# A change to a kernel

A Trainium2 kernel in raw Bass. Each change is traced through the code before it is run; then its result is given, and at the end why.

## The inputs

The reference program's inputs, by name, type and shape:

~~~text
x: float32 [1024, 512]
src: int32 [17408]
dst: int32 [17408]
L0_gnn_W_rel1: float32 [512, 512]
L0_gnn_b_rel1: float32 [512]
L0_gnn_W_root1: float32 [512, 512]
L0_gnn_W_lin1: float32 [512, 512]
L0_gnn_b_lin1: float32 [512]
L0_gnn_W_rel2: float32 [512, 512]
L0_gnn_b_rel2: float32 [512]
L0_gnn_W_root2: float32 [512, 512]
L0_gnn_W_lin2: float32 [512, 512]
L0_gnn_b_lin2: float32 [512]
L0_mix_ln1_s: float32 [2, 512]
L0_mix_ln1_b: float32 [2, 512]
L0_mix_Wq: float32 [2, 512, 512]
L0_mix_bq: float32 [2, 512]
L0_mix_Wk: float32 [2, 512, 512]
L0_mix_bk: float32 [2, 512]
L0_mix_Wv: float32 [2, 512, 512]
L0_mix_bv: float32 [2, 512]
L0_mix_Wo: float32 [2, 512, 512]
L0_mix_bo: float32 [2, 512]
L0_mix_proj: float32 [2, 256, 64]
L0_mix_ln2_s: float32 [2, 512]
L0_mix_ln2_b: float32 [2, 512]
L0_mix_W1: float32 [2, 512, 2048]
L0_mix_b1: float32 [2, 2048]
L0_mix_W2: float32 [2, 2048, 512]
L0_mix_b2: float32 [2, 512]
L0_ffn_router_w: float32 [512, 8]
L0_ffn_w1: float32 [8, 512, 32]
L0_ffn_b1: float32 [8, 32]
L0_ffn_w2: float32 [8, 32, 512]
L0_ffn_b2: float32 [8, 512]
L0_ffn_gamma: float32 [8, 512]
L0_ffn_beta: float32 [8, 512]
~~~

## The kernel

This version passes the check below. Parts that the changes do not touch are left out, as marked.

~~~python
import concourse.bass as bass
from concourse import mybir
from contextlib import ExitStack
N, D, P = 1024, 512, 128
NT, KT = N // P, D // P
H = 2
NH, DH, M = 8, 64, 256
# ... lines 8 to 15 stand in the diff
LAYERS = 2
EPS_LN, EPS_MOE, EPS_K = 1e-5, 1e-6, 1e-4
DN = float(DH) ** -0.25
SLOTS, PIECES = 4, 2
MIX_SLOTS = 4 + 2 * FC
# ... lines 21 to 23 left out
BANKS = 4
f32, f32r = mybir.dt.float32, mybir.dt.float32r
bf16, f16, i32, u32 = mybir.dt.bfloat16, mybir.dt.float16, mybir.dt.int32, mybir.dt.uint32
RMAX = bass.bass_isa.ReduceOp.max
ALU, ACT, AX = mybir.AluOpType, mybir.ActivationFunctionType, mybir.AxisListType
def numbered(names):
    return {name: i for i, name in enumerate(names)}
STEPS = NH // 2 * (NT // 2)
def by_halves(product):
    return [(*product, m, h) for h in range(H) for m in range(KT)]
def normed_product(turned, product, ahead):
    blocks = by_halves(product)
    turns = [[(turned, h, k) for k in range(KT)] for h in range(H)]
    return turns[0] + blocks[:ahead] + turns[1] + blocks[ahead:]
F0_ORDER = normed_product("n2", ("f", 0), KT - 2)
# ... lines 39 to 50 stand in the diff
def attention_order():
    for g in range(STEPS + 2):
        pair, s = divmod(g, NT // 2)
# ... lines 54 to 68 left out
def ring_v_attention():
    for what, g in attention_order():
        if what == "ddk":
            yield from ddk_jobs(*ddk_ahead(g))
            if g == 0:
# ... lines 74 to 80 stand in the diff
    + ddk_jobs(0)
    + [("turned", 1), ("norm", 2), ("turned", 2), ("norm", 3)]
    + list(ring_v_attention())
# ... lines 84 to 86 left out
NV = len(MIX_V)
assert all(len(jobs) % BANKS == 0 for jobs in A_JOBS) and NV % BANKS == 0
MIX_SPLIT = numbered([n for n in A_JOBS[1] if n[0] in ("n1", "n2", "f")])
NS = len(MIX_SPLIT)
# ... lines 91 to 100 left out
EXPERT_V = numbered(
    ["logits"]
    + [("hot", h) for h in range(H)]
    + [("mask", q, m, h) for h in range(H) for q in range(2) for m in range(2)]
# ... lines 105 to 111 stand in the diff
        sb = lambda name, shape, dt=f32: ctx.enter_context(nc.sbuf_tensor(name, shape, dt))
        ident = sb("ident", [P, P])
        iota8 = sb("iota8", [P, 2 * EXP])
# ... lines 115 to 132 left out
        nkall = sb("nkall", [P, NH // 2, 2])
        kbias = sb("kbias", [P, NH // 2, 2, NT])
        qmax = sb("qmax", [P, 2, 2, 2])
# ... lines 136 to 146 stand in the diff
        KB = 1024
# ... lines 148 to 154 stand in the diff
        arena = sb("arena", [P, (top - offs["slots"]) // 4])
        at = lambda name, shape, dt, region, skip=0: nc.alloc_sbuf_tensor_at(name, shape, dt, offset=offs[region] + skip)
        Whi = at("w_hi", [P, SLOTS, KT, 512], f32r, "slots")
# ... lines 158 to 160 left out
        hT = at("ht_hi", [P, KT, N], f32r, "ht"), at("ht_lo", [P, KT, N], f32r, "ht", 16 * KB)
# ... lines 162 to 171 left out
        work = at("work", [P, 4, 512], f32, "work")
# ... lines 173 to 176 left out
        fT = [(at("f0_hi", [P, KT, N], f32r, "q"), at("f0_lo", [P, KT, N], f32r, "k")),
              (at("f1_hi", [P, KT, N], f32r, "v"), at("f1_lo", [P, KT, N], f32r, "v", 16 * KB))]
        xt_hi = [at(f"xt_hi{n}", [P, KT // 2, N], f32r, "slots", 24 * KB + 32 * KB * n) for n in range(2)]
        xt_lo = at("xt_lo", [P, KT, N], f32r, "nat")
# ... lines 181 to 198 stand in the diff
        h1 = at("h1", [P, 2, N], f32, "q")
        small_sb = at("small_sb", [3 * SET, 2, D], f32, "slots")
        small_hi = at("small_hi", [3 * SET, 2, D], f32r, "slots", 4 * KB)
# ... lines 202 to 224 left out
        psA = ctx.enter_context(nc.psum_tensor("ps_a", [P, BANKS, 512], f32))
        psV = ctx.enter_context(nc.psum_tensor("ps_v", [P, BANKS, 512], f32))
        a_full, a_empty = sem("a_full"), sem("a_empty")
        v_full, v_empty = sem("v_full"), sem("v_empty")
        consts_in, par_in, ends_in, iota_in, ident_in, again_in = (sem(s) for s in
# ... lines 230 to 232 left out
        xt_stored, xt_in, xt_high = sem("xt_stored"), sem("xt_in"), sem("xt_high")
        w_in = [sem("w_in0"), sem("w_in1")]
        w_split = sem("w_split")
        staged, split = sem("staged"), sem("split")
        sq_high, sq_split, sq_summed, mask_ready = sem("sq_high"), sem("sq_split"), sem("sq_summed"), sem("mask_ready")
        sq_ready, hi_ready, proj_split = sem("sq_ready"), sem("hi_ready"), sem("proj_split")
        normed = sem("normed")
        var_ready, eps_added, rstd_ready = sem("var_ready"), sem("eps_added"), sem("rstd_ready")
        kmax_ready, kall_ready, kbias_ready = sem("kmax_ready"), sem("kall_ready"), sem("kbias_ready")
        expk_done, vsum_added = sem("expk_done"), sem("vsum_added")
        qbias_ready = sem("qbias_ready")
# ... lines 244 to 256 stand in the diff
        router_ready, logit_copied, scale_ready = sem("router_ready"), sem("logit_copied"), sem("scale_ready")
        shifted = sem("shifted")
        rows_in, moe_in = sem("rows_in"), sem("moe_in")
        w_high, high, p_high = sem("w_high"), sem("high"), sem("p_high")
        held = sem("held")
        stats_done, x_normed, nkall_done = sem("stats_done"), sem("x_normed"), sem("nkall_done")
        qmax_done, rden_done, ends_done = sem("qmax_done"), sem("rden_done"), sem("ends_done")
        XT = H * KT
        A_BASE, V_BASE, S_BASE = sum(map(len, A_JOBS)), LAYERS * NV, LAYERS * NS
# ... lines 266 to 269 left out
        GV = V_BASE
# ... lines 271 to 277 left out
        W_GNN = LAYERS * MIX_SLOTS
        def free(i):
            return i + 1
        def done(i):
            return i + (1 + BANKS)
        def hold(engine):
            engine.sem_inc(held, 1)
        def nodes(t):
# ... lines 286 to 294 stand in the diff
        @block.sync
        def _(sp):
            for t in range(1, NT, 2):
                sp.dma_start(nat[:, t, :], x[t * P:(t + 1) * P, :]).then_inc(x_in[t // 4], 16)
                if t == 3:
                    sp.dma_start(ident[:], ident_c).then_inc(ident_in, 16)
            for j in range(PIECES):
                sp.dma_start(stage[:, j, :], wstream[0, j]).then_inc(w_in[j], 16)
            sp.dma_start(ends_i[:], ends_c).then_inc(ends_in, 16)
            sp.dma_start(group_no[:], group_c.partition_broadcast(P)).then_inc(ends_in, 16)
# ... lines 305 to 310 stand in the diff
                for j in range(PIECES):
                    sp.wait_ge(w_split, s * PIECES + (j - 1))
                    sp.dma_start(stage[:, j, :], wstream[s, j]).then_inc(w_in[j], 16)
            load(1)
            load(2)
            sp.wait_ge(a_empty, done(A_JOBS[0][XT_ORDER[-1]]))
# ... lines 317 to 326 left out
        def _(pe):
            def mm3(ps, left, right, first, last):
                nc.tensor.matmul(ps, left[0], right[0], start=first, stop=False)
                nc.tensor.matmul(ps, left[0], right[1], start=False, stop=False)
                return nc.tensor.matmul(ps, left[1], right[0], start=False, stop=last)
            def part(tensors, k, columns):
                return tensors[0][:, k, columns], tensors[1][:, k, columns]
            def weight(slot, k, columns=slice(0, 512)):
                return Whi[:, slot, k, columns], Wlo[:, slot, k, columns]
# ... lines 336 to 338 left out
            def bank_v(i, base=0):
                pe.wait_ge(v_empty, base + free(i))
                return psV[:, i % BANKS, :]
            def turn(ps, sources, full):
                for n, source in enumerate(sources):
                    last = nc.tensor.transpose(ps[:, nodes(n)], source, ident[:])
                last.then_inc(full, 1)
# ... lines 346 to 349 left out
            def into_nat(w, left, t, ps):
                for k in range(KT):
                    last = mm3(ps, part(left, k, nodes(t)), w(k), k == 0, k == KT - 1)
                return last
            def slot_of(n):
                return lambda k, columns=slice(0, 512): weight(n, k, columns)
            pe.wait_ge(ident_in, 16)
            def mix_layer(L):
                MIX_A, a0, v0, s0 = A_JOBS[L], A_OFF[L], L * NV, L * NS
                def bank(ring, name):
                    return bank_a(MIX_A[name], a0) if ring == "a" else bank_v(MIX_V[name], v0)
# ... lines 361 to 403 left out
                                                        start=i == 0, stop=i == 1)
                            if n == 1:
                                last.then_inc(full, 1)
# ... lines 407 to 412 stand in the diff
                for t in range(NT):
                    need_split(("n1", t // 4, KT - 1))
                    into_nat(slot, hT, t, bank("v", ("v", t))).then_inc(v_full, 1)
# ... lines 416 to 484 left out
                for kind, c in FFN_ORDER:
                    slot = weight_slot((kind, c))
                    if kind == "f":
                        for name in by_halves(("f", c)) if c else F0_ORDER[KT:]:
                            if name[0] == "n2":
                                turn_normed(name)
                                continue
# ... lines 492 to 535 stand in the diff
                w0 = L * (GNN_SLOTS * PIECES)
                pe.wait_ge(w_split, w0 + (W_GNN + 2) * PIECES)
                for h in range(H):
# ... lines 539 to 644 left out
        def _(act):
# ... lines 646 to 660 left out
            def high_weight(s, slot):
                for j in range(PIECES):
                    act.wait_ge(w_in[j], s * 16 + 16)
                    nc.scalar.activation(Whi[:, slot, 2 * j:2 * j + 2, :].rearrange("p a b -> p (a b)"), stage[:, j, :],
                                         ACT.Copy).then_inc(w_high, 1)
            high_weight(0, SLOT_OF["v"])
            load_parameters(0)
            def mix_layer(L):
                MIX_A, a0, s0, v0 = A_JOBS[L], A_OFF[L], L * NS, L * NV
# ... lines 670 to 675 stand in the diff
                def out(name, func, **how):
                    evacuate(MIX_A[name], MIX_SPLIT[name], a0, s0, func, **how)
                def column(n):
                    return col_sb[:, n:n + 1]
                for name in N1_ORDER:
                    k = name[2]
                    out(name, ACT.Identity, scale=column(k), bias=column(4 + k))
                    if L == 0 and name == N1_ORDER[KT - 1]:
                        high_weight(1, SLOT_OF["k"])
                        act.wait_ge(rstd_x_ready, 1)
                        for t in range(NT):
                            nc.scalar.activation(Xm[:, t, :], nat[:, t, :], ACT.Identity, scale=rstd_x[:, t:t + 1],
                                                 bias=shift_x[:, t:t + 1]).then_inc(x_normed, 1)
# ... lines 689 to 695 left out
                def exp_k(pair, first, last):
                    act.wait_ge(kbias_ready, L * (NH // 2) + (pair + 1))
                    for n in range(first, last):
                        j, t = divmod(n, NT)
                        nc.scalar.activation(expk[pair % 2][:, j, t, :], expk[pair % 2][:, j, t, :], ACT.Exp, scale=DN,
                                             bias=kbias[:, pair, j, t:t + 1]).then_inc(expk_done, 1)
                for n, name in enumerate(QK_ORDER):
# ... lines 703 to 711 left out
                    nc.scalar.activation(sq[:, n % 2, :], psA[:, i % BANKS, :], ACT.Square,
                                         bias=bias).then_inc(sq_ready, 1)
# ... lines 714 to 720 left out
                for g in range(STEPS):
                    pair, s = divmod(g, NT // 2)
                    for j in range(2):
# ... lines 724 to 727 left out
                        for n in range(2):
                            last = nc.scalar.activation(work[:, j, M * n:M * (n + 1)],
                                                        psA[:, i % BANKS, M * n:M * (n + 1)], ACT.Exp, scale=DN,
                                                        bias=qbias[:, g % 4, j, n:n + 1])
                        last.then_inc(a_empty, 1)
                        part_ = 2 * ((s + 2) % 4) + j
                        if part_ < 6 and NT // 2 <= g + 2 <= STEPS + 1 and g + 2 < 4 * (NH // 2):
                            exp_k((g + 2) // 4, (2 * NT * part_ + 5) // 6, (2 * NT * (part_ + 1) + 5) // 6)
                for h in range(H):
                    for k in range(KT):
# ... lines 738 to 778 stand in the diff
                    evacuate(GA + n, SP_G + n, L * 16, L * 16, ACT.Identity, True, bias=gbias(L, n % KT))
                if L < LAYERS - 1:
                    for n in range(H * KT):
                        evacuate(GA + 8 + n, SP_G + 8 + n, L * 16, L * 16, ACT.Relu, True, bias=gbias(L, 4 + n % KT))
            act.dma_start(small_sb[:], small).then_inc(moe_in, 16)
            act.dma_start(repl[:], repl_c).then_inc(moe_in, 16)
            act.dma_start(w2_sb[:], w2).then_inc(moe_in, 16)
            def hidden(h):
                for m in range(2):
                    i = MA_H[h] + m
                    act.wait_ge(a_full, i + 1)
                    nc.scalar.activation(h1[:, m, half(h)], psA[:, i % BANKS, :], ACT.Relu,
                                         bias=b1_sb[:, m:m + 1]).then_inc(a_empty, 1)
# ... lines 792 to 811 left out
        def _(pool):
# ... lines 813 to 853 left out
            nc.gpsimd.tensor_tensor(shift_x[:], mv[:, 0:NT, 0], rstd_x[:], ALU.mult).then_inc(p_chain, 1)
            pool.wait_ge(p_chain, 4)
            nc.gpsimd.tensor_scalar(shift_x[:], shift_x[:], -1.0, None, ALU.mult).then_inc(rstd_x_ready, 1)
            pool.wait_ge(split, done(MIX_SPLIT[N1_ORDER[KT - 1]]))
# ... lines 858 to 883 stand in the diff
                MIX_A, a0, v0 = A_JOBS[L], A_OFF[L], L * NV
                w_base = L * MIX_SLOTS
                NEXT_SLOTS = [SLOT_OF[n] for n in W_NAMES[:3]] if L == 0 else [0, 1, 2]
                def load(n, last_user):
                    ring, name = last_user
                    if ring == "a":
                        pool.wait_ge(a_full, a0 + (MIX_A[name] + 1))
                    else:
                        pool.wait_ge(v_full, v0 + (MIX_V[name] + 1))
                    split_weight(w_base + n, SLOT_OF[W_NAMES[n]] if n < 12 else NEXT_SLOTS[n - 12])
                for t in range(1, NT):
# ... lines 895 to 897 left out
                    nc.gpsimd.tensor_tensor(vsum[:], V[:, 0, :, :] if t == 1 else vsum[:], V[:, t, :, :],
                                            ALU.add).then_inc(vsum_added, 1)
                for pair in range(NH // 2):
                    pool.wait_ge(kmax_ready, L * (NH // 2) + (pair + 1))
                    hold(pool)
                    nc.gpsimd.partition_all_reduce(kall[:, pair, :], kmax1[:, pair, :], P, RMAX).then_inc(kall_ready, 1)
# ... lines 904 to 909 stand in the diff
                load(6, ("a", ("ddq", STEPS - 1, 1)))
                load(7, ("v", ("wo", NT - 1)))
                for n, (kind, c) in zip(range(8, 15), [FFN_ORDER[i] for i in (0, 1, 2, 3, *LATE_USERS[L])]):
# ... lines 913 to 958 left out
        def _(dve):
# ... lines 960 to 979 left out
            def split_block(n, base, hi, lo, after=None):
                dve.wait_ge(a_empty, after)
                nc.vector.tensor_copy(hi, work[:, n % 4, :]).then_inc(high, 1)
                dve.wait_ge(high, base + (n + 1))
                nc.vector.tensor_tensor(lo, work[:, n % 4, :], hi.bitcast(f32), ALU.subtract).then_inc(split, 1)
            steps = [0]
            def then(instruction):
# ... lines 987 to 997 stand in the diff
                for j in range(PIECES):
                    whole = slice(2 * j, 2 * j + 2)
                    hi, lo = (w[:, slot, whole, :].rearrange("p a b -> p (a b)") for w in (Whi, Wlo))
                    dve.wait_ge(w_high, s * PIECES + (j + 1))
                    nc.vector.tensor_tensor(lo, stage[:, j, :], hi.bitcast(f32), ALU.subtract).then_inc(w_split, 1)
# ... lines 1003 to 1009 left out
            def mix_layer(L):
                MIX_A, a0, v0, s0 = A_JOBS[L], A_OFF[L], L * NV, L * NS
# ... lines 1012 to 1033 left out
                for t in range(NT):
                    ps = job("v", t)
                    nc.vector.tensor_tensor(V[:, t, :, 1:1 + P], ps.rearrange("p (h d) -> p h d", d=P),
                                            rows_sb[:, 0, :].rearrange("p (h d) -> p h d", d=P), ALU.add).then_inc(v_empty, 1)
                    if t == 2:
                        for k in range(KT):
                            split_t(("n1", 1, k), hT, k, 1)
# ... lines 1041 to 1052 stand in the diff
                    dve.wait_ge(sq_ready, L * len(QK_ORDER) + (n + 1))
                    nc.vector.tensor_copy(sq_hi[:, n % 2, :], sq[:, n % 2, :]).then_inc(sq_high, 1)
                    dve.wait_ge(sq_high, L * len(QK_ORDER) + (n + 1))
                    nc.vector.tensor_tensor(sq_lo[:, n % 2, :], sq[:, n % 2, :], sq_hi[:, n % 2, :].bitcast(f32),
                                            ALU.subtract).then_inc(sq_split, 1)
# ... lines 1058 to 1065 left out
                def low_parts(n):
                    which, m, h = QK_ORDER[n]
                    i, dest = MIX_A[QK_ORDER[n]], qS if which == "q" else kS
                    column = 8 + 4 * (which == "k") + m
# ... lines 1070 to 1154 left out
                def onto_residual(name, t):
                    ps = job(*name)
                    nc.vector.tensor_tensor(Xm[:, t, :], ps, Xm[:, t, :], ALU.add).then_inc(v_empty, 1)
                def final_residual(name, t, n):
                    onto_residual(name, t)
                    dve.wait_ge(v_empty, v0 + done(MIX_V[name]))
# ... lines 1161 to 1167 stand in the diff
                    if t == NT - 3:
                        for name in F0_ORDER[:KT]:
                            split_t(name, hT, name[2], 0)
                normalise_half(residual, nat, normed, 1, L * 4, LN_MIX)
                for kind, c in FFN_ORDER:
                    if kind == "f":
                        for name in by_halves(("f", c)) if c else F0_ORDER[KT:]:
                            if name[0] == "n2":
# ... lines 1176 to 1181 stand in the diff
                        for t in range(NT):
                            if c == 0:
                                last = nc.vector.tensor_tensor(Xm[:, t, :], Xm[:, t, :], rows_sb[:, 1, :], ALU.add)
                                last.then_inc(*((rows_used, 1) if t == NT - 1 else (row_added, 1)))
# ... lines 1186 to 1204 stand in the diff
                nc.vector.tensor_copy(Pr[0][:, t, :], psV[:, i % BANKS, :]).then_inc(p_high, 1)
# ... lines 1206 to 1231 stand in the diff
                def split_stage(stage_):
                    for h in range(H):
                        dve.wait_ge(a_full, L * 16 + (GA + 8 * stage_ + KT * (h + 1)))
# ... lines 1235 to 1345 left out
def kernel(**inputs):
# ... lines 1347 to 1360 left out
        for kind, c in FFN_ORDER:
# ... lines 1362 to 1375 left out
    data = {
# ... lines 1377 to 1379 left out
        "cols": np.stack([np.concatenate([columns(m(n)[l]) for n in ("ln1_s", "ln1_b", "bq", "bk", "ln2_s", "ln2_b", "b1")],
                                         axis=1) for l in range(LAYERS)]),
# ... lines 1382 to 1386 left out
        "lin_row_c": g("b_lin2"),
        "high_c": np.tile(np.repeat([[1, 0], [0, 1], [1, 0], [1, 0]], EXP, axis=0), (3, 1)).astype(np.float32),
        "w2": e("w2").reshape(2, P, D).transpose(1, 0, 2),
# ... lines 1390 to 1404 stand in the diff
~~~

## The check

Each version is built for the chip and then run in the instruction-level simulator with its race detector on. The run must end, and the outputs must be finite and agree with the reference within bounds. A version can fail by a data race, a semaphore race, a deadlock, NaN or inf, wrong values, a read of memory that it has not written, or a refusal by the build. The simulator fills memory that was never written with NaN and refuses most reads of bytes that still belong to an earlier tile.

## Change 1, to the kernel above

~~~diff
--- before.py
+++ after.py
@@ -8,8 +8,9 @@
 MT = M // P
 E_TOT = 2 * 8192 + 1024
 EC = E_TOT // P
-GC = 4
-EG = EC // GC
+WIN, NW = 64, N // 64
+FIXED, LOOPED = 8, 2
+FIELD = 256
 EXP, EF = 8, 32
 SET = 32
 FC = 4
@@ -39,12 +40,30 @@
 N1_ORDER = [("n1", h, k) for h in range(H) for k in range(KT)]
 QK_ORDER = by_halves(("k",)) + by_halves(("q",))
 XT_ORDER = [("xt", h, k) for h in range(H) for k in range(KT)]
+FFN_ORDER = [("f", 0), ("f", 1), ("g", 0), ("f", 2), ("g", 1), ("f", 3), ("g", 2), ("g", 3)]
+def ffn_blocks(kind, c):
+    return by_halves(("f", c)) if kind == "f" else [("g", c, t) for t in range(NT)]
+BLOCK_NO = numbered([block for product in FFN_ORDER for block in ffn_blocks(*product)])
+BAND = len(BLOCK_NO) // (NW // LAYERS) - 1
+def window_behind(block):
+    n, place = divmod(BLOCK_NO[block], BAND)
+    return n if place == BAND - 1 and n < NW // LAYERS else None
+def hot_part(block):
+    n, place = divmod(BLOCK_NO[block], BAND)
+    return (n, place - 1) if 1 <= place <= 4 and n < NW // LAYERS else None
+def ffn_ring_a():
+    yield from F0_ORDER[:KT]
+    for kind, c in FFN_ORDER:
+        for block in F0_ORDER[KT:] if (kind, c) == ("f", 0) else ffn_blocks(kind, c):
+            if block[0] != "g":
+                yield block
+            if block[0] != "n2" and window_behind(block) is not None:
+                yield "win", window_behind(block)
 LATER_A = (
     QK_ORDER
     + [("ddq", g, j) for g in range(STEPS) for j in range(2)]
     + [("o", h, k) for h in range(H) for k in range(KT)]
-    + F0_ORDER
-    + [block for c in range(1, FC) for block in by_halves(("f", c))]
+    + list(ffn_ring_a())
 )
 A_JOBS = [numbered(N1_ORDER + (XT_ORDER if L == 0 else []) + LATER_A) for L in range(LAYERS)]
 A_OFF = [0, len(A_JOBS[0])]
@@ -74,7 +93,6 @@
                 yield "turned", 3
         elif what != "ddq":
             yield from ((what, g, j) for j in range(2))
-FFN_ORDER = [("f", 0), ("f", 1), ("g", 0), ("f", 2), ("g", 1), ("f", 3), ("g", 2), ("g", 3)]
 MIX_V = numbered(
     [("v", t) for t in range(NT)]
     + [("norm", 0), ("turned", 0), ("norm", 1)]
@@ -105,7 +123,7 @@
     + list(expert_order())
 )
 def build(nc, x, ends_c, wstream, cols, rows, projt, gcols, b1col, small, w2, ident_c, headmask_c,
-          repl_c, iota_c, group_c, iota8_c, high_c, lin_row_c, xt_d, out):
+          repl_c, iota_c, group_c, window_c, iota8_c, high_c, lin_row_c, xt_d, adj_d, out):
     ctx = ExitStack()
     with ctx:
         sem = lambda name: ctx.enter_context(nc.semaphore(name))
@@ -136,11 +154,11 @@
         qbias = sb("qbias", [P, 4, 2, 2])
         rden = sb("rden", [P, 2, 2, 2])
         eps_k = sb("eps_k", [P, 1])
-        span_p = sb("span_p", [P, 2, NT])
-        span = sb("span", [P, 2, NT])
-        bound = sb("bound", [P, 5, NT])
-        bound_i = sb("bound_i", [P, 5, NT], i32)
-        most_b = sb("most_b", [P, 2, NT])
+        span = sb("span", [P, 2])
+        bound = sb("bound", [P, 4])
+        bound_i = sb("bound_i", [P, 1], i32)
+        window_no = sb("window_no", [P, 2])
+        most_b = sb("most_b", [P, NW])
         most_p = sb("most_p", [P, 1])
         most = sb("most", [P, 1])
         most_i = sb("most_i", [P, 1], i32)
@@ -148,7 +166,7 @@
         offs, top = {}, (nc.sbuf_base + 31) // 32 * 32
         for name, size in [("slots", 64 * KB), ("stage", 8 * KB), ("xm", 16 * KB), ("ht", 32 * KB), ("q", 16 * KB),
                            ("k", 16 * KB), ("v", 16 * KB + 256), ("nat", 16 * KB), ("work", 8 * KB), ("rows", 6 * KB + 32),
-                           ("ctx", 2 * KB + 32), ("proj", 2 * KB)]:
+                           ("ctx", 2 * KB + 32), ("proj", 2 * KB), ("hots", 14 * KB + 128)]:
             offs[name] = top
             top += size
         assert top <= nc.sbuf_usable_end
@@ -181,18 +199,23 @@
         x_again = [at(f"x_again{h}", [P, NT // 2, D], f32, "slots", 24 * KB + 32 * KB * h) for h in range(2)]
         adj = at("adj", [P, NT, N], f32, "q")
         Pr = at("p_hi", [P, NT, D], f32r, "v"), at("p_lo", [P, NT, D], f32r, "v", 16 * KB)
-        ends_i = at("ends_i", [P, 2, EC], i32, "q")
-        ends_again = at("ends_again", [P, 2, EC], i32, "ctx")
-        ends_f = at("ends_f", [P, 2, EC], f32, "proj")
-        block_i = at("block_i", [P, EC], i32, "q", 2 * EC * 4)
-        block_f = at("block_f", [P, EC], f32, "q", 3 * EC * 4)
-        group_no = at("group_no", [P, 2, EC], f32, "q", 4 * EC * 4)
-        spans = at("spans", [P, 2, NT, EC], f32, "q", 6 * EC * 4)
-        hot_src = at("hot_src", [P, GC, N], bf16, "work")
-        iota = at("iota", [P, N], f16, "rows")
-        hot_dst = at("hot_dst", [P, GC, P], bf16, "rows", 2 * KB)
-        zeros = at("zeros", [P, P], bf16, "rows", 3 * KB)
-        adj_nat = [at("adj_nat0", [P, 512], f32, "ctx"), at("adj_nat1", [P, 512], f32, "rows", 3 * KB + 256)]
+        hot_key = at("hot_key", [P, FIXED, 512], bf16, "hots")
+        hot_low = at("hot_low", [P, FIXED, P], bf16, "hots", 8 * KB)
+        more_key = at("more_key", [P, LOOPED, 512], bf16, "hots", 10 * KB)
+        more_low = at("more_low", [P, LOOPED, P], bf16, "hots", 12 * KB)
+        key = at("key", [P, FIELD + LOOPED + FIXED], f32, "hots", 12 * KB + 512)
+        low_src = at("low_src", [P, FIELD + LOOPED + FIXED], f16, "hots", 13 * KB + 576)
+        key_win = at("key_win", [P, FIXED], f32, "hots", 14 * KB + 96)
+        low_win = at("low_win", [P, FIXED], f16, "hots", 14 * KB + 64)
+        iota = at("iota", [P, 512], f16, "rows", 4 * KB)
+        adj_win = [at("adj_win0", [P, NT, WIN], f32, "ctx"), at("adj_win1", [P, NT, WIN], f32, "proj")]
+        ends_i = at("ends_i", [P, 2, EC], i32, "hots")
+        group_no = at("group_no", [P, 2, EC], f32, "hots", 2 * KB)
+        part_i = at("part_i", [P, EC], i32, "hots", 4 * KB)
+        part_f = at("part_f", [P, EC], f32, "hots", 5 * KB)
+        block_p = at("block_p", [P, 2, EC], f32, "hots", 6 * KB)
+        block_all = at("block_all", [P, 2, EC], f32, "hots", 8 * KB)
+        reached = at("reached", [P, 2, EC], f32, "hots", 10 * KB)
         lin_row = at("lin_row", [P, D], f32, "rows")
         lin_sum = at("lin_sum", [P, 2, D], f32, "rows", 2 * KB)
         Xf = at("xf", [P, NT, D], f32, "k")
@@ -244,13 +267,12 @@
         rows_used, row_added, x_added, o_high = sem("rows_used"), sem("row_added"), sem("x_added"), sem("o_high")
         v_chain = sem("v_chain")
         p_chain = sem("p_chain")
-        hot_ready, hot_used = sem("hot_ready"), sem("hot_used")
-        bound_step = sem("bound_step")
+        hot_ready = sem("hot_ready")
         span_ready, span_all, bounds_ready = sem("span_ready"), sem("span_all"), sem("bounds_ready")
+        more_ready = [sem(f"more_ready{w}") for w in range(NW)]
+        more_used = [sem(f"more_used{w}") for w in range(NW)]
         most_ready, most_all, most_loaded = sem("most_ready"), sem("most_all"), sem("most_loaded")
-        zeros_ready = sem("zeros_ready")
-        adj_full, adj_copied, adj_turned, adj_done = (sem(s) for s in
-            ("adj_full", "adj_copied", "adj_turned", "adj_done"))
+        adj_stored, adj_in = sem("adj_stored"), sem("adj_in")
         gate_in, gate_exp = sem("gate_in"), sem("gate_exp")
         hots_ready, relu_done, summed, stored = sem("hots_ready"), sem("relu_done"), sem("summed"), sem("stored")
         small_step, lin_row_in = sem("small_step"), sem("lin_row_in")
@@ -286,9 +308,9 @@
             return slice(t * P, (t + 1) * P)
         def half(h):
             return slice(h * 512, (h + 1) * 512)
-        def group_bounds(engine, b):
-            load = lambda n, least, most: engine.value_load(bound_i[0:1, n, bass.ds(b, 1)], min_val=least, max_val=most)
-            return load(0, 0, EG - 1), load(1, 1, EG), load(4, 0, (NT + 1) * EG)
+        def window_bounds(engine, w):
+            packed = engine.value_load(bound_i[w:w + 1, 0:1], min_val=0, max_val=(1 << 24) - 1)
+            return (packed >> 8) & (FIELD - 1), packed & (FIELD - 1), packed >> 16
         def expert_done(engine, *name):
             engine.wait_ge(v_empty, done(MV + EXPERT_V[name if len(name) > 1 else name[0]]))
         block = ctx.enter_context(nc.Block())
@@ -305,6 +327,7 @@
             sp.dma_start(headmask[:], headmask_c).then_inc(consts_in, 16)
             sp.dma_start(gcol_sb[:], gcols).then_inc(consts_in, 16)
             sp.dma_start(b1_sb[:], b1col).then_inc(consts_in, 16)
+            sp.dma_start(window_no[:], window_c).then_inc(ends_in, 16)
             sp.dma_start(iota8[:], iota8_c).then_inc(consts_in, 16)
             sp.dma_start(high_rows[:], high_c).then_inc(consts_in, 16)
             def load(s):
@@ -407,6 +430,23 @@
                 def ddk(pair, tiles=range(NT // 2)):
                     for s in tiles:
                         scores(kS, pair, s, [bank("v", ("ddk", pair, s, j)) for j in range(2)], v_full)
+                def count_window(block):
+                    n = window_behind(block)
+                    if n is None:
+                        return
+                    w = L * (NW // LAYERS) + n
+                    ps = bank("a", ("win", n))
+                    pe.wait_ge(hot_ready, w + 1)
+                    first, end, offset = window_bounds(pe, w)
+                    for c in range(FIXED - 1):
+                        nc.tensor.matmul(ps, hot_low[:, c, :], hot_key[:, c, :], start=c == 0, stop=False)
+                    with pe.Fori(first + FIXED, end, LOOPED) as c:
+                        pe.wait_ge(more_ready[w], c + offset + LOOPED)
+                        for i in range(LOOPED):
+                            last = nc.tensor.matmul(ps, more_low[:, i, :], more_key[:, i, :], start=False, stop=False)
+                        last.then_inc(more_used[w], LOOPED)
+                    nc.tensor.matmul(ps, hot_low[:, FIXED - 1, :], hot_key[:, FIXED - 1, :], start=False,
+                                     stop=True).then_inc(a_full, 1)
                 for name in N1_ORDER[:KT]:
                     turn_normed(name)
                 slot = weight_slot("v")
@@ -492,44 +532,19 @@
                             _, _, m, h = name
                             need_split(("n2", h, KT - 1))
                             into_t(slot, hT, m, h, bank("a", name)).then_inc(a_full, 1)
+                            count_window(name)
                     else:
                         need_split(("f", c, KT - 1, H - 1))
                         for t in range(NT):
                             into_nat(slot, fT[c % 2], t, bank("v", ("g", c, t))).then_inc(v_full, 1)
+                            count_window(("g", c, t))
             for L in range(LAYERS):
                 mix_layer(L)
-            pe.wait_ge(a_empty, done(A_BASE - 1))
-            pe.wait_ge(bounds_ready, 1)
-            pe.wait_ge(zeros_ready, 1)
-            pe.wait_ge(iota_in, 16)
-            for b in range(NT):
-                first, end, base = group_bounds(pe, b)
-                pe.wait_ge(adj_copied, b + 1)
-                for s in range(2):
-                    nc.tensor.matmul(psA[:, s, :], zeros[:], iota[:, half(s)], start=True, stop=False)
-                with pe.Fori(first, end) as c:
-                    for u in range(2):
-                        pe.wait_ge(hot_ready, (c + base) * 2 + (u + 1))
-                        for chunk in (2 * u, 2 * u + 1):
-                            for s in range(2):
-                                last = nc.tensor.matmul(psA[:, s, :], hot_dst[:, chunk, :], hot_src[:, chunk, half(s)],
-                                                        start=False, stop=False)
-                        last.then_inc(hot_used, 1)
-                for s in range(2):
-                    last = nc.tensor.matmul(psA[:, s, :], zeros[:], iota[:, half(s)], start=False, stop=True)
-                last.then_inc(adj_full, 1)
-                if b == 0:
-                    pe.wait_ge(xt_in, 32)
-                    pe.wait_ge(w_split, (W_GNN + 1) * PIECES)
-                ps = bank_v(GV + b)
-                for k in range(KT):
-                    last = mm3(ps, part(hT, k, nodes(b)), weight(0, k), k == 0, k == KT - 1)
-                last.then_inc(v_full, 1)
-                pe.wait_ge(adj_copied, b + 2)
-                pe.wait_ge(adj_done, b * 2 + 2)
-                for s in range(2):
-                    turn(psA[:, 2 + s, :], [adj_nat[s][:, nodes(n)] for n in range(4)], adj_turned)
-            pe.wait_ge(adj_done, 2 * NT + 2)
+            pe.wait_ge(xt_in, 32)
+            pe.wait_ge(w_split, (W_GNN + 1) * PIECES)
+            for t in range(NT):
+                into_nat(slot_of(0), hT, t, bank_v(GV + t)).then_inc(v_full, 1)
+            pe.wait_ge(adj_in, 32)
             pe.wait_ge(most_loaded, 1)
             largest = pe.value_load(most_i[0:1, 0:1], min_val=0, max_val=E_TOT)
             for L in range(LAYERS):
@@ -670,6 +685,7 @@
                 if L >= 1:
                     act.wait_ge(a_empty, a0 + BANKS)
                     act.wait_ge(rows_used, L)
+                    act.wait_ge(adj_stored, 16 * L * (NW // LAYERS))
                     act.wait_ge(v_empty, v0 + 1)
                     load_parameters(L)
                 act.wait_ge(par_in, L * 32 + 32)
@@ -738,41 +754,41 @@
                         i = MIX_A[("o", h, k)]
                         act.wait_ge(a_full, a0 + (i + 1))
                         nc.scalar.activation(hT[0][:, k, half(h)], psA[:, i % BANKS, :], ACT.Copy).then_inc(o_high, 1)
-                for c in range(FC):
-                    for name in by_halves(("f", c)) if c else F0_ORDER:
-                        if name[0] == "n2":
-                            k = name[2]
-                            out(name, ACT.Identity, scale=column(16 + k), bias=column(20 + k))
-                        else:
-                            out(name, ACT.Gelu_apprx_tanh, bias=column(24 + 4 * c + name[2]))
+                act.wait_ge(v_empty, v0 + done(MIX_V[("wo", 0)]))
+                act.dma_start(iota[:], iota_c.partition_broadcast(P)).then_inc(iota_in, 16)
+                def take_window(n):
+                    w, i = L * (NW // LAYERS) + n, MIX_A[("win", n)]
+                    act.wait_ge(a_full, a0 + (i + 1))
+                    if w >= 2:
+                        act.wait_ge(adj_stored, 16 * (w - 1))
+                    nc.scalar.activation(adj_win[w % 2][:].rearrange("p a b -> p (a b)"), psA[:, i % BANKS, :], ACT.Copy,
+                                         accum_out=most_b[:, w:w + 1]).then_inc(a_empty, 1)
+                    act.wait_ge(a_empty, a0 + done(i))
+                    act.dma_start(adj_d[:, :, w * WIN:(w + 1) * WIN], adj_win[w % 2][:]).then_inc(adj_stored, 16)
+                for name in ffn_ring_a():
+                    if name[0] == "n2":
+                        k = name[2]
+                        out(name, ACT.Identity, scale=column(16 + k), bias=column(20 + k))
+                    elif name[0] == "win":
+                        take_window(name[1])
+                    else:
+                        out(name, ACT.Gelu_apprx_tanh, bias=column(24 + 4 * name[1] + name[2]))
+                        if L == LAYERS - 1 and name == ("f", FC - 1, KT - 1, H - 1):
+                            act.wait_ge(xt_stored, 48)
+                            for i in range(2):
+                                act.dma_start(hT[i][:].bitcast(f32), xt_d[i]).then_inc(xt_in, 16)
             for L in range(LAYERS):
                 mix_layer(L)
             def gbias(L, n):
                 return gcol_sb[:, L * 8 + n:L * 8 + n + 1]
-            act.wait_ge(rows_used, LAYERS)
-            act.dma_start(iota[:], iota_c.partition_broadcast(P)).then_inc(iota_in, 16)
-            act.dma_start(ends_again[:], ends_c).then_inc(ends_in, 16)
-            act.wait_ge(a_full, A_BASE)
-            act.wait_ge(xt_stored, 48)
-            for i in range(2):
-                act.dma_start(hT[i][:].bitcast(f32), xt_d[i]).then_inc(xt_in, 16)
+            act.wait_ge(v_full, V_BASE - NT)
+            act.wait_ge(adj_stored, 16 * NW)
+            for h in range(H):
+                act.dma_start(adj[:, :, half(h)], adj_d[:, :, half(h)]).then_inc(adj_in, 16)
             act.wait_ge(v_full, V_BASE)
             for t in range(NT):
                 act.dma_start(x_again[t // 4][:, t % 4, :], x[t * P:(t + 1) * P, :]).then_inc(again_in, 16)
-            act.sem_inc(adj_copied, 1)
-            act.sem_inc(adj_done, 2)
-            with act.Fori(0, NT) as b:
-                act.wait_ge(adj_full, b + 1)
-                hold(act)
-                for s in range(2):
-                    last = nc.scalar.activation(adj_nat[s][:], psA[:, s, :], ACT.Copy,
-                                                accum_out=most_b[:, s, bass.ds(b, 1)])
-                last.then_inc(adj_copied, 1)
-                for s in range(2):
-                    act.wait_ge(adj_turned, b * 2 + (s + 1))
-                    hold(act)
-                    nc.scalar.activation(adj[:, 4 * s:4 * s + 4, bass.ts(b, P)],
-                                         psA[:, 2 + s, :].rearrange("p (a b) -> p a b", b=P), ACT.Copy).then_inc(adj_done, 1)
+            act.wait_ge(rows_used, LAYERS)
             act.dma_start(lin_row[:], lin_row_c.partition_broadcast(P)).then_inc(lin_row_in, 16)
             for L in range(LAYERS):
                 for n in range(H * KT):
@@ -858,26 +874,6 @@
             low_weight(1, SLOT_OF["k"])
             pool.wait_ge(split, done(MIX_SPLIT[N1_ORDER[-1]]))
             split_weight(2, SLOT_OF["q"])
-            pool.wait_ge(span_ready, 1)
-            nc.gpsimd.partition_all_reduce(span[:].rearrange("p a b -> p (a b)"), span_p[:].rearrange("p a b -> p (a b)"),
-                                           P, RMAX).then_inc(span_all, 1)
-            pool.wait_ge(span_all, 1)
-            bound_steps = [0]
-            def then(instruction):
-                bound_steps[0] += 1
-                instruction.then_inc(bound_step, 1)
-                pool.wait_ge(bound_step, bound_steps[0])
-            first_, end_, count_, before_, base_ = (bound[:, n, :] for n in range(5))
-            nc.gpsimd.tensor_scalar(end_, span[:, 0, :], 1.0, None, ALU.max)
-            then(nc.gpsimd.tensor_scalar(count_, span[:, 0, :], 1.0, float(EG), ALU.min, ALU.mult))
-            then(nc.gpsimd.tensor_tensor(first_, count_, span[:, 1, :], ALU.subtract))
-            nc.gpsimd.memset(before_[:, 0:1], 0.0)
-            then(nc.gpsimd.tensor_tensor(count_, end_, first_, ALU.subtract))
-            for b in range(NT - 1):
-                then(nc.gpsimd.tensor_tensor(before_[:, b + 1:b + 2], before_[:, b:b + 1], count_[:, b:b + 1], ALU.add))
-            then(nc.gpsimd.tensor_tensor(base_, before_, first_, ALU.subtract))
-            then(nc.gpsimd.tensor_scalar(base_, base_, float(EG), None, ALU.add))
-            nc.gpsimd.tensor_copy(bound_i[:], bound[:]).then_inc(bounds_ready, 1)
             pool.wait_ge(xt_stored, 48)
             LATE_USERS = [(5, 6, 4), (4, 5, 6)]
             def mix_layer(L):
@@ -904,6 +900,10 @@
                     if pair == 0:
                         load(3, ("a", QK_ORDER[-1]))
                 load(4, ("a", QK_ORDER[-1]))
+                if L == 0:
+                    pool.wait_ge(span_ready, 1)
+                    nc.gpsimd.partition_all_reduce(block_all[:].rearrange("p a b -> p (a b)"),
+                                                   block_p[:].rearrange("p a b -> p (a b)"), P, RMAX).then_inc(span_all, 1)
                 both_halves(L * 4, LN_MIX)
                 pool.wait_ge(split, L * NS + done(MIX_SPLIT[("n2", H - 1, KT - 1)]))
                 load(5, ("a", ("ddq", STEPS - 1, 1)))
@@ -987,11 +987,6 @@
                 steps[0] += 1
                 instruction.then_inc(v_chain, 1)
                 dve.wait_ge(v_chain, steps[0])
-            def block_spans(r):
-                for b in range(NT):
-                    last = nc.vector.scalar_tensor_tensor(out=spans[:, r, b, :], in0=block_f[:], scalar=float(b),
-                                                          in1=group_no[:, r, :], op0=ALU.is_equal, op1=ALU.mult)
-                return last
             residual = lambda t: Xm[:, t, :]
             loaded = lambda t: nat[:, t, :]
             def low_weight(s, slot):
@@ -1041,12 +1036,6 @@
                     if L == 0 and t in (4, 6):
                         split_residual(t // 2 - 2)
                 if L == 0:
-                    dve.wait_ge(ends_in, 32)
-                    then(nc.vector.tensor_scalar(block_i[:], ends_i[:, 1, :], 7, None, ALU.arith_shift_right))
-                    then(nc.vector.tensor_copy(block_f[:], block_i[:]))
-                    block_spans(0)
-                    then(block_spans(1))
-                    nc.vector.tensor_reduce(span_p[:], spans[:], axis=AX.X, op=ALU.max).then_inc(span_ready, 1)
                     dve.wait_ge(consts_in, 80)
                     nc.vector.tensor_copy(headmask_r[:], headmask[:]).then_inc(mask_ready, 1)
                 def split_squares(n):
@@ -1161,7 +1150,80 @@
                     statistics(residual, [t])
                     if t % 4 == 3:
                         aggregate(half_tiles(t // 4), L * 4 + (n + t // 4 + 1))
+                def blocks():
+                    dve.wait_ge(ends_in, 48)
+                    then(nc.vector.tensor_scalar(part_i[:], ends_i[:, 1, :], 6, None, ALU.arith_shift_right))
+                    then(nc.vector.tensor_copy(block_p[:, 0, :], part_i[:]))
+                    nc.vector.tensor_scalar(block_p[:, 1, :], block_p[:, 0, :], -1.0, None, ALU.mult).then_inc(span_ready, 1)
+                def keys():
+                    nc.vector.memset(key[:], -1.0)
+                    then(nc.vector.memset(low_src[:], 0.0))
+                    then(nc.vector.tensor_copy(key[:, 0:EC], ends_i[:, 1, :]))
+                    then(nc.vector.scalar_tensor_tensor(out=key[:, 0:EC], in0=block_p[:, 0, :], scalar=float(7 * WIN),
+                                                        in1=key[:, 0:EC], op0=ALU.mult, op1=ALU.add))
+                    then(nc.vector.tensor_scalar(part_i[:], ends_i[:, 0, :], 7, None, ALU.arith_shift_right))
+                    then(nc.vector.tensor_copy(part_f[:], part_i[:]))
+                    then(nc.vector.scalar_tensor_tensor(out=key[:, 0:EC], in0=part_f[:], scalar=float(WIN), in1=key[:, 0:EC],
+                                                        op0=ALU.mult, op1=ALU.add))
+                    then(nc.vector.tensor_scalar(part_i[:], ends_i[:, 0, :], P - 1, None, ALU.bitwise_and))
+                    then(nc.vector.tensor_copy(low_src[:, 0:EC], part_i[:]))
+                def bounds():
+                    dve.wait_ge(span_all, 1)
+                    for r in range(2):
+                        last = nc.vector.scalar_tensor_tensor(out=reached[:, r, :], in0=block_all[:, r, :],
+                                                              scalar=window_no[:, r:r + 1], in1=group_no[:, r, :],
+                                                              op0=ALU.is_ge, op1=ALU.mult)
+                    then(last)
+                    then(nc.vector.tensor_reduce(span[:], reached[:], axis=AX.X, op=ALU.max))
+                    first_, end_, packed_ = (bound[:, n:n + 1] for n in range(3))
+                    then(nc.vector.tensor_scalar(first_, span[:, 0:1], -1.0, float(EC), ALU.mult, ALU.add))
+                    then(nc.vector.tensor_scalar(end_, first_, float(FIXED + 1), None, ALU.add))
+                    then(nc.vector.tensor_tensor(end_, end_, span[:, 1:2], ALU.max))
+                    then(nc.vector.tensor_scalar(packed_, first_, float(256 - 65536), float((FIELD - FIXED) * 65536), ALU.mult, ALU.add))
+                    then(nc.vector.tensor_tensor(packed_, packed_, end_, ALU.add))
+                    then(nc.vector.tensor_copy(bound_i[:], packed_))
+                    for w in range(NW):
+                        dve.sem_inc(more_ready[w], FIELD)
+                        dve.sem_inc(more_used[w], FIELD)
+                    dve.sem_inc(bounds_ready, 1)
+                def one_hots(block):
+                    if hot_part(block) is None:
+                        return
+                    n, part = hot_part(block)
+                    w = L * (NW // LAYERS) + n
+                    if part == 0:
+                        if w == 0:
+                            bounds()
+                        if n == 0:
+                            dve.wait_ge(iota_in, 16 * (L + 1))
+                        if n:
+                            dve.wait_ge(a_full, a0 + (MIX_A[("win", n - 1)] + 1))
+                        bounds_of[0] = window_bounds(dve, w)
+                        first = bounds_of[0][0]
+                        nc.vector.tensor_scalar(key_win[:], key[:, bass.ds(first, FIXED)], float(-8 * WIN * w), None, ALU.add)
+                        then(nc.vector.tensor_copy(low_win[:], low_src[:, bass.ds(first, FIXED)]))
+                        nc.vector.tensor_tensor(hot_low[:], iota[:, 0:P].unsqueeze(1).to_broadcast([P, FIXED, P]),
+                                                low_win[:].unsqueeze(2).to_broadcast([P, FIXED, P]), ALU.is_equal)
+                    elif part < 3:
+                        for c in range(4 * part - 4, 4 * part):
+                            last = nc.vector.tensor_scalar(hot_key[:, c, :], iota[:], key_win[:, c:c + 1], None, ALU.is_equal)
+                        if part == 2:
+                            last.then_inc(hot_ready, 1)
+                    else:
+                        first, end, offset = bounds_of[0]
+                        with dve.Fori(first + FIXED, end, LOOPED) as c:
+                            dve.wait_ge(more_used[w], c + offset)
+                            nc.vector.tensor_tensor(more_low[:], iota[:, 0:P].unsqueeze(1).to_broadcast([P, LOOPED, P]),
+                                                    low_src[:, bass.ds(c, LOOPED)].unsqueeze(2).to_broadcast([P, LOOPED, P]),
+                                                    ALU.is_equal)
+                            for i in range(LOOPED):
+                                last = nc.vector.tensor_scalar(more_key[:, i, :], iota[:], key[:, bass.ds(c + i, 1)],
+                                                               float(-8 * WIN * w), ALU.subtract, ALU.is_equal)
+                            last.then_inc(more_ready[w], LOOPED)
+                bounds_of = [None]
                 for t in range(NT):
+                    if L == 0 and t in (1, 2):
+                        (blocks if t == 1 else keys)()
                     final_residual(("wo", t), t, LN_MIX)
                     if t == 4:
                         normalise_half(residual, nat, normed, 0, L * 4, LN_MIX)
@@ -1176,6 +1238,7 @@
                                 split_t(name, hT, name[2], 1)
                             else:
                                 split_t(name, fT[c % 2], *name[2:])
+                                one_hots(name)
                     else:
                         if c:
                             dve.wait_ge(v_empty, v0 + done(MIX_V[("g", c - 1, NT - 1)]))
@@ -1186,19 +1249,15 @@
                                 dve.wait_ge(*((rows_used, L + 1) if t == NT - 1 else (row_added, L * (NT - 1) + t + 1)))
                             if c < FC - 1 or L == LAYERS - 1:
                                 onto_residual(("g", c, t), t)
+                                one_hots(("g", c, t))
                                 continue
                             final_residual(("g", c, t), t, LN_MIX + 2)
                             if t == 5:
                                 normalise_half(residual, nat1, normed, 0, L * 4, LN_MIX + 2)
             for L in range(LAYERS):
                 mix_layer(L)
-            nc.vector.memset(zeros[:], 0.0).then_inc(zeros_ready, 1)
-            dve.wait_ge(ends_in, 48)
-            then(nc.vector.tensor_copy(ends_f[:], ends_again[:]))
-            dve.wait_ge(iota_in, 16)
-            dve.wait_ge(bounds_ready, 1)
-            dve.sem_inc(hot_ready, 2 * EG)
-            dve.sem_inc(hot_used, 2 * EG + 2)
+            dve.wait_ge(a_empty, done(A_BASE - 1))
+            nc.vector.tensor_reduce(most_p[:], most_b[:], axis=AX.X, op=ALU.max).then_inc(most_ready, 1)
             def take_p(t, i, base, p_base):
                 dve.wait_ge(v_full, base + (i + 1))
                 hold(dve)
@@ -1206,26 +1265,8 @@
                 dve.wait_ge(p_high, p_base)
                 nc.vector.tensor_tensor(Pr[1][:, t, :], psV[:, i % BANKS, :], Pr[0][:, t, :].bitcast(f32),
                                         ALU.subtract).then_inc(v_empty, 1)
-            def one_hots(b):
-                first, end, base = group_bounds(dve, b)
-                with dve.Fori(first, end) as c:
-                    for u in range(2):
-                        dve.wait_ge(hot_used, (c + base) * 2 + (u + 1))
-                        for chunk in (2 * u, 2 * u + 1):
-                            edge = c * GC + chunk
-                            nc.vector.tensor_scalar(hot_dst[:, chunk, :], iota[:, bass.ts(b, P)],
-                                                    ends_f[:, 1, bass.ds(edge, 1)], None, ALU.is_equal)
-                            last = nc.vector.tensor_scalar(hot_src[:, chunk, :], iota[:],
-                                                           ends_f[:, 0, bass.ds(edge, 1)], None, ALU.is_equal)
-                        last.then_inc(hot_ready, 1)
-            one_hots(0)
-            for b in range(1, NT):
-                one_hots(b)
-                take_p(b - 1, GV + b - 1, 0, b)
-            take_p(NT - 1, GV + NT - 1, 0, NT)
-            dve.wait_ge(adj_copied, NT + 1)
-            nc.vector.tensor_reduce(most_p[:], most_b[:].rearrange("p a b -> p (a b)"), axis=AX.X,
-                                    op=ALU.max).then_inc(most_ready, 1)
+            for t in range(NT):
+                take_p(t, GV + t, 0, t + 1)
             dve.wait_ge(most_all, 1)
             nc.vector.tensor_copy(most_i[:], most[:]).then_inc(most_loaded, 1)
             for L in range(LAYERS):
@@ -1390,15 +1431,17 @@
         "ident_c": np.eye(P, dtype=np.float32),
         "headmask_c": (2 * np.arange(KT)[:, None] + np.arange(P)[:, None, None] // DH == np.arange(NH)).astype(np.float32),
         "repl_c": (hidden // EF == np.arange(2 * SET)[:, None] % SET).astype(np.float32),
-        "iota_c": np.arange(N, dtype=np.float16),
-        "group_c": np.stack([np.arange(EC) // GC + 1, EG - np.arange(EC) // GC]).astype(np.float32),
+        "iota_c": np.arange(512, dtype=np.float16),
+        "group_c": np.stack([EC - np.arange(EC), np.arange(EC) + 1]).astype(np.float32),
+        "window_c": np.stack([np.arange(P), -np.arange(P)], axis=1).astype(np.float32),
         "iota8_c": np.tile(np.arange(EXP, dtype=np.float32), (P, 2)),
     }
-    nc = bacc.Bacc("TRN2", target_bir_lowering=False, num_devices=1)
+    nc = bacc.Bacc("TRN2", target_bir_lowering=False, num_devices=1, dynamic_dma_scratch_size=1024)
     data = {n: np.ascontiguousarray(v) for n, v in data.items()}
     aps = {n: nc.dram_tensor(n, v.shape, mybir.dt.from_np(v.dtype), kind="ExternalInput").ap() for n, v in data.items()}
     out = nc.dram_tensor("out", (N, D), f32, kind="ExternalOutput").ap()
     xt_d = nc.dram_tensor("xt_d", (2, P, KT, N), f32, kind="Internal").ap()
-    build(nc, xt_d=xt_d, out=out, **aps)
+    adj_d = nc.dram_tensor("adj_d", (P, NT, N), f32, kind="Internal").ap()
+    build(nc, xt_d=xt_d, adj_d=adj_d, out=out, **aps)
     r = run_bass_kernel_spmd(nc, [data], core_ids=[0])
     return r.results[0]["out"]
~~~

### Trace

1. Hunks in order.
- Constants: `WIN, NW = 64, N // 64` (16 windows), `FIXED, LOOPED = 8, 2`, `FIELD = 256`; EC stays 17408/128 = 136.
- Orders: eight ("win", n) jobs enter ring A per layer.
- Small tensors: `bound`, `span`, `bound_i`, `window_no` and `most_b` are reshaped.
- Arena: a "hots" region of 14 KiB + 128. `iota` moves to rows + 4 KiB, `adj_win` goes to ctx and proj.
- Semaphores: `more_ready[w]`, `more_used[w]`, `adj_stored`, `adj_in` arrive; the adj ring semaphores go.
- SP: a third `ends_in` DMA.
- PE: `count_window`; the old adjacency loop is removed.
- ACT: `take_window`, stores to `adj_d`, an earlier reload of hT and a load of adj.
- Pool: one all-reduce instead of the bounds chain.
- DVE: `blocks`, `keys`, `bounds`, `one_hots`.
- Host: new constants, `adj_d`, a DMA scratch of 1024.

2. Space. The arena was about 202.3 KiB and becomes about 216.5 KiB. The scratch falls from 16 KiB to 1 KiB, which gives back 15 KiB against growth of 14.1 KiB. The other tensors are partly left out, so no total can be formed; the balance is favourable.

3. Do tensors in "hots" collide harmfully?
- `key` spans 12800 to 13864 and `low_src` spans 13888 to 14420 (266 × 2 bytes).
- `low_win` starts at 14400, inside `low_src`, at element 256. Real reads reach about first + 8 + 2 ≤ 147, so elements 256 and up are never used. All the writers are DVE, in order.
- `hot_key` (0 to 8 KiB) covers `ends_i`, `group_no`, `part_i`, `part_f` and `block_p`; `hot_low` covers `block_all`; `more_key` covers `reached`. DVE writes them after `bounds()`, which waits `span_all`, so Pool has finished with `block_p`.

4. Is the arithmetic right?
- key = dst + 448·(dst>>6) + 64·(src>>7) = 512·block + 64·(src>>7) + dst%64. Subtracting 512w gives 0..511 only for block w. Padding keys of −1 never match.
- The output row is src%128, and column (src>>7, dst%64) matches `adj_win[p, a, 64]` and `adj[p, a, dst]`.
- packed = (248−first)·65536 + first·256 + end, below 2^24 and so exact.
- At the first trip c = first+8, c+offset = 256 = FIELD: DVE passes, `more_ready` becomes 258, and PE waits for 258. The second trip waits `more_used` ≥ 258, which PE's increment of 2 gives. The last trip follows the same rule; end ≥ first+9 gives at least one trip.

5. Can the interleaving deadlock?
- There are 64 blocks and BAND = 7. Parts fall at 7n+1..7n+4 and the window follows block 7n+6.
- In part 3, a second trip makes DVE wait for PE to reach the window, while blocks 7n+5 and 7n+6 are still unserved by DVE. They need two work slots or two V banks out of four, and both are free.
- At the boundary n = 6, block 46 is in f3, 47 is f3's last and 48 is g2's first. g2 needs f2, which was split long before. n = 5 ends in f3 blocks 40 and 41, held in work slots.
- Part 0 for n ≥ 1 waits for window n−1, which sits behind block 7n−1, already passed.
- Pool's `span_ready` comes from `blocks` at t = 1, before the statistics of t = 3 that `both_halves` needs. No cycle appears.

6. Ring counts. Eight jobs are added per layer, so divisibility by BANKS is kept. PE, ACT and `ffn_ring_a` use the same order, and win 7 is the last A job. `done(A_BASE - 1)` therefore covers `most_b`.

7. Is `more_key` overwritten too early between windows? Within a layer the a_full wait on n−1 closes it. For n = 0 of layer 1, DVE has already split n1 blocks of layer 1, whose evacuation follows win 7 of layer 0.

8. Reloads. hT is reloaded after ACT evacuates the last f3 block, the last reader of hT in that layer. adj over q and k waits `v_full, V_BASE - NT`, so g2 has read fT[0]. It also waits `adj_stored` 256, the whole total, so the DRAM read follows every store. `adj_win1` overwrites proj in layer 0; `load_parameters`, whose body is left out, comes after `adj_stored` 128.

9. Does `take_window` protect its two buffers? The lines are `if w >= 2: act.wait_ge(adj_stored, 16 * (w - 1))` and, at the end, `act.dma_start(adj_d..., adj_win[w % 2][:]).then_inc(adj_stored, 16)`.
- w = 0: issues store 0, no wait.
- w = 1: issues store 1, with no wait for store 0. Up to 32 increments are outstanding.
- w = 2: waits for 16, then overwrites `adj_win[0]`. The 16 may be made of 15 from store 0 and 1 from store 1.
- w = 3: waits for 32, with stores 1 and 2 outstanding. The shape is the same.
- w = 15: waits for 224, with stores 13 and 14 possibly open.

The Trainium skill, in its DMA page on why a DMA increments by 16, says two DMAs in flight sharing one semaphore let a wait pass before the earlier one has landed, and calls for one semaphore per in-flight slot. It also says completion is not FIFO per issuing engine, so the shared ACT queue does not close this.

10. Does another wait close it? Between store 1 and the wait at w = 2, ACT waits on a_full and splits, none of which depends on a store. The waits of 128 (layer 1) and 256 are whole totals, hence sound, but come too late for w = 2. The kernel's own `w_in = [sem("w_in0"), sem("w_in1")]` keeps one semaphore per slot; `adj_stored` does not.

11. Remaining places. `iota_in` counts one DMA per layer, and the second is issued long after the first was waited for. `ends_in` 48 is a full total of three. `more_used` takes DVE's initial 256 before any PE increment. PE's value loads follow `hot_ready`, which follows the write of `bound_i`.

12. Weighing. Arithmetic, ring order and deadlock checks close. The open fault is the partial wait on `adj_stored` at w = 2, which increments of two unordered stores can meet; the overwrite of `adj_win[0]` during its store is the consequence. In simulated timing the stores probably finish well before, so values would survive, and the report would come from the race detector as a semaphore race. Whether the detector treats DMAs of one queue as ordered is the main uncertainty. The forecast is a semaphore race.

Verdict before the run: it fails with a semaphore race (chance of passing: 42 in 100).

### Result

The version failed with a semaphore race.

~~~text
SemaphoreRace: Activation (I-7764) waits for semaphore $183 adj_stored >= 16, which can be met by Activation (I-7730) (incremented it to 16) and also by Activation (I-7755) (incremented it to 32): on hardware the wait may pass after either.
~~~

## Trying a fix

Step 9 found this: I-7764 is the wait at w = 2 for `adj_stored` >= 16, and I-7730 and I-7755 are likely stores 0 and 1, incrementing to 16 and 32. Each `adj_win` slot needs its own semaphore, and the two waits on totals need both.

~~~diff
--- before.py
+++ after.py
@@ -273,5 +273,5 @@
         more_used = [sem(f"more_used{w}") for w in range(NW)]
         most_ready, most_all, most_loaded = sem("most_ready"), sem("most_all"), sem("most_loaded")
-        adj_stored, adj_in = sem("adj_stored"), sem("adj_in")
+        adj_stored, adj_in = [sem("adj_stored0"), sem("adj_stored1")], sem("adj_in")
         gate_in, gate_exp = sem("gate_in"), sem("gate_exp")
         hots_ready, relu_done, summed, stored = sem("hots_ready"), sem("relu_done"), sem("summed"), sem("stored")
@@ -686,5 +686,6 @@
                     act.wait_ge(a_empty, a0 + BANKS)
                     act.wait_ge(rows_used, L)
-                    act.wait_ge(adj_stored, 16 * L * (NW // LAYERS))
+                    for slot_stored in adj_stored:
+                        act.wait_ge(slot_stored, 8 * L * (NW // LAYERS))
                     act.wait_ge(v_empty, v0 + 1)
                     load_parameters(L)
@@ -761,9 +762,9 @@
                     act.wait_ge(a_full, a0 + (i + 1))
                     if w >= 2:
-                        act.wait_ge(adj_stored, 16 * (w - 1))
+                        act.wait_ge(adj_stored[w % 2], 16 * (w // 2))
                     nc.scalar.activation(adj_win[w % 2][:].rearrange("p a b -> p (a b)"), psA[:, i % BANKS, :], ACT.Copy,
                                          accum_out=most_b[:, w:w + 1]).then_inc(a_empty, 1)
                     act.wait_ge(a_empty, a0 + done(i))
-                    act.dma_start(adj_d[:, :, w * WIN:(w + 1) * WIN], adj_win[w % 2][:]).then_inc(adj_stored, 16)
+                    act.dma_start(adj_d[:, :, w * WIN:(w + 1) * WIN], adj_win[w % 2][:]).then_inc(adj_stored[w % 2], 16)
                 for name in ffn_ring_a():
                     if name[0] == "n2":
@@ -783,5 +784,6 @@
                 return gcol_sb[:, L * 8 + n:L * 8 + n + 1]
             act.wait_ge(v_full, V_BASE - NT)
-            act.wait_ge(adj_stored, 16 * NW)
+            for slot_stored in adj_stored:
+                act.wait_ge(slot_stored, 8 * NW)
             for h in range(H):
                 act.dma_start(adj[:, :, half(h)], adj_d[:, :, half(h)]).then_inc(adj_in, 16)
~~~

Before window w its slot has had w // 2 stores, so the wait for 16 * (w // 2) counts all of them; the next store on that slot is issued after the wait. The totals become 64 per slot at layer 1 and 128 at the end. One more semaphore is used. The main risk is a second fault hidden by this one, in the reused regions or the looped one-hots, where left-out lines take part. Chance of passing: 77 in 100.

The patched version passed the check.

The run confirms the cure: each buffer reuse now waits for every increment issued so far on its own semaphore. The patched version was not run on a chip. Two stores may still be outstanding, so no overlap is given up; the price is one more semaphore. The waits for 64 and 128 per slot are whole totals and were not tested apart from the rest. The printed lines show no other place to mend.

## Why change 1 failed

The rule is on the Trainium skill's DMA page: each engine adds its own +1 when its share has landed, so while two DMAs that share a semaphore are in flight, a count short of their total does not say whose increments it holds. Before the change no DMA took part here: `adj_nat` was read by PE transposes, and `adj_turned` held ACT back before the next block.

A chip can be harmed: the page records stale data from this pattern on trn2. Here a lagging engine of store 0 could read window 2's counts.

The trace in hindsight. Step 9 decided it, and its counts for w = 3 and w = 15 recompute: waits of 32 and 224, with two stores possibly open each time. Step 10 holds too: among the printed lines no other wait helps. Step 1's list slips, calling `window_no` reshaped when the diff adds it new. The field offsets of step 3, the first loop wait of 256 in step 4 and the block positions of step 5 also recompute.

Step 2 had no total, and the parts of steps 5, 7 and 8 on `both_halves`, the layer 1 evacuation and `load_parameters` lean on left-out lines. The patched version's pass bears them out only as far as the check goes. Step 12's "probably finish well before" is a guess that no run measured. Its doubt is settled: the checker does not accept the shared ACT queue as ordering these increments.

To carry over. When a double-buffered DMA store is added, count the increments outstanding at each buffer-reuse wait: if it leaves out a store already issued on that semaphore, and nothing ordered that store's increments after the counted ones, that store can help to meet it. One semaphore per buffer avoids this; so does issuing the later store only after a wait for the earlier one's full count, which gives up the overlap.
